# A change to a kernel

A Trainium2 kernel in Tile for eight cores. Each change is traced through the code before it is run; then its result is given, and at the end why.

## The inputs

From the reference program:

~~~python
kernel_name = 'mk_hybrid_d1_jaxref_r8_c690c8'
~~~

The reference program's inputs, by name, type and shape, before any split over the cores:

~~~text
L0_attn_a_x: bfloat16 [1, 1024, 256]
L0_attn_a_Wqkv: bfloat16 [256, 768]
L0_attn_a_Wo: bfloat16 [256, 256]
L0_attn_b_W_c: bfloat16 [256, 64]
L0_attn_b_W_cp: bfloat16 [256, 192]
L0_attn_b_W_qc: bfloat16 [192, 2048]
L0_attn_b_W_qr: bfloat16 [192, 1024]
L0_attn_b_W_kc: bfloat16 [64, 2048]
L0_attn_b_W_kr: bfloat16 [256, 64]
L0_attn_b_W_v: bfloat16 [64, 2048]
L0_attn_b_W_o: bfloat16 [2048, 256]
L0_attn_b_W_idx: bfloat16 [256, 1024]
L0_attn_b_W_gate: bfloat16 [256, 8]
L0_attn_b_W_sq: bfloat16 [128, 128]
L0_attn_b_W_sk: bfloat16 [128, 128]
L0_attn_b_W_sv: bfloat16 [128, 128]
L0_attn_b_W_iout: bfloat16 [128, 256]
L0_ffn_w_fc: bfloat16 [1024, 256]
L0_ffn_w_proj: bfloat16 [256, 1024]
~~~

## The kernel

This version passes the check below.

~~~python
import math
import numpy as np
from concourse import bass, mybir
from concourse.kernels.custom_comms.mesh import tile_mesh_einops_device
A = mybir.AluOpType
F = mybir.ActivationFunctionType
X = mybir.AxisListType.X
bf = mybir.dt.bfloat16
f32 = mybir.dt.float32
CORES = ("core_a", "core_b", "hbm")
GROUPS = [list(range(8))]
NEG = -1.0e30
QB, QEPS = 128.0, 1e-6
def input_shard_spec():
    c = CORES
    return {
        "L0_attn_a_x": (None, c, None),
        "L0_attn_b_W_qc": (None, c),
        "L0_attn_b_W_qr": (None, c),
        "L0_attn_b_W_kc": (None, c),
        "L0_attn_b_W_v": (None, c),
        "L0_attn_b_W_o": (c, None),
        "L0_attn_b_W_idx": (None, c),
        "L0_ffn_w_fc": (c, None),
        "L0_ffn_w_proj": (None, c),
    }
def _rope_tables():
    inv = 1.0 / 10000.0 ** (np.arange(0, 64, 2)[:32].astype(np.float32) / 64)
    fr = np.outer(np.arange(1024, dtype=np.float32), inv)
    cos, sin = np.cos(fr).T, np.sin(fr).T
    c2 = np.concatenate([cos, cos], 0)
    s2 = np.concatenate([-sin, sin], 0)
    t = np.concatenate([c2, s2], 1)
    return np.concatenate([t, t], 0).astype(np.float32)
ET = mybir.EngineType
def kernel(tc, ins, outs):
    nc = tc.nc
    out = outs[0]
    from contextlib import ExitStack
    with ExitStack() as ctx:
        cp = ctx.enter_context(tc.sbuf_pool(name="const", bufs=1))
        wp = ctx.enter_context(tc.sbuf_pool(name="work", bufs=3))
        pp = ctx.enter_context(tc.sbuf_pool(name="probs", bufs=4))
        ps_s = ctx.enter_context(tc.psum_pool(name="ps_s", bufs=2))
        ps_t = ctx.enter_context(tc.psum_pool(name="ps_t", bufs=3))
        ps_o = ctx.enter_context(tc.psum_pool(name="ps_o", bufs=1))
        sched = ExitStack()
        ctx.push(sched)
        sched.enter_context(tc.manual_schedule(engines={ET.PE, ET.Activation, ET.DVE, ET.SP, ET.Pool}))
        P = lambda n: ins["L0_attn_b_" + n][:, :]
        def sb(name, shape, dt=bf):
            return cp.tile(shape, dt, name=name)
        def wt(name, shape, dt=bf, tag=None):
            return wp.tile(shape, dt, name=name, tag=tag or name)
        def mbank(name, shape, dt=f32):
            return ps_t.tile(shape, dt, name=name, tag="t")
        def vcopy(o, i):
            nc.vector.tensor_copy(out=o, in_=i)
        def acopy(o, i, scale=1.0):
            nc.scalar.activation(out=o, in_=i, func=F.Copy, scale=scale)
        def mm(o, l, r, start, stop):
            nc.tensor.matmul(o, lhsT=l, rhs=r, start=start, stop=stop)
        x0 = sb("x0", [128, 256])
        nc.sync.dma_start(out=x0[:], in_=ins["L0_attn_a_x"][0])
        eye_d = nc.inline_tensor(np.eye(128, dtype=np.float32), name="eye128")
        idf = sb("idf", [128, 128], f32)
        nc.scalar.dma_start(out=idf[:], in_=eye_d[:])
        pid = nc.sync.partition_id()
        wq = sb("wq", [128, 2, 3, 32])
        wqkv = ins["L0_attn_a_Wqkv"]
        for j in range(3):
            nc.sync.dma_start(
                out=wq[:, :, j, :],
                in_=wqkv[:, bass.ds(pid * 32 + 256 * j, 32)].rearrange("(k p) c -> p k c", p=128))
        wff = sb("wff", [128, 2, 256])
        nc.scalar.dma_start(out=wff[:, 0, :], in_=ins["L0_ffn_w_fc"][:, :])
        nc.scalar.dma_start(out=wff[:, 1, :].rearrange("p (t o) -> p t o", t=2),
                            in_=ins["L0_ffn_w_proj"].rearrange("(t p) o -> p t o", p=128))
        def load(name, shape, src):
            t = sb(name, shape)
            nc.sync.dma_start(out=t[:], in_=src)
            return t
        wqr0 = load("wqr0", [128, 128], P("W_qr")[0:128, :])
        wqr1 = load("wqr1", [64, 128], P("W_qr")[128:192, :])
        wkr = load("wkr", [128, 2, 64], P("W_kr").rearrange("(k p) c -> p k c", p=128))
        wc = load("wc", [128, 2, 64], P("W_c").rearrange("(k p) c -> p k c", p=128))
        wqc0 = load("wqc0", [128, 256], P("W_qc")[0:128, :])
        wqc1 = load("wqc1", [64, 256], P("W_qc")[128:192, :])
        wkc = load("wkc", [64, 256], P("W_kc"))
        wv = load("wv", [64, 256], P("W_v"))
        wcp = load("wcp", [128, 2, 192], P("W_cp").rearrange("(k p) c -> p k c", p=128))
        woa = load("woa", [128, 2, 256], ins["L0_attn_a_Wo"].rearrange("(k p) c -> p k c", p=128))
        wo = load("wo", [128, 2, 256], P("W_o").rearrange("(h p) c -> p h c", p=128))
        wg = load("wg", [128, 2, 8], P("W_gate").rearrange("(k p) c -> p k c", p=128))
        rope_d = nc.inline_tensor(_rope_tables(), name="ropetab")
        rope_v = rope_d.rearrange("p (a t) -> p a t", a=2)
        rto = sb("rto", [128, 2, 128], f32)
        nc.sync.dma_start(out=rto[:], in_=rope_v[:, :, bass.ds(pid * 128, 128)])
        rt = sb("rt", [128, 2, 1024], f32)
        nc.sync.dma_start(out=rt[:], in_=rope_v)
        widx = load("widx", [128, 2, 128], P("W_idx").rearrange("(k p) c -> p k c", p=128))
        wsm = sb("wsm", [128, 4, 128])
        for j, n in enumerate(["W_sq", "W_sk", "W_sv"]):
            nc.sync.dma_start(out=wsm[:, j, :], in_=P(n))
        nc.sync.dma_start(out=wsm[:, 3, :], in_=P("W_iout")[:, 0:128])
        own_d = nc.inline_tensor(np.tile(np.arange(64, dtype=np.float32), (8, 1)), name="ownid")
        own8 = sb("own8", [8, 8], f32)
        nc.sync.dma_start(out=own8[:], in_=own_d[:, bass.ds(pid * 8, 8)])
        tok_d = nc.inline_tensor(np.arange(1, 129, dtype=np.float32).reshape(128, 1), name="tokid")
        tok = sb("tok", [128, 1], f32)
        nc.sync.dma_start(out=tok[:], in_=tok_d[:])
        zero = sb("zero", [128, 512])
        nc.vector.memset(zero[:], 0.0)
        onesf = sb("onesf", [128, 128], f32)
        nc.vector.memset(onesf[:], 1.0)
        mhalf = sb("mhalf", [128, 1], f32)
        nc.vector.memset(mhalf[:], -0.5)
        sgn = sb("sgn", [128, 4], f32)
        nc.vector.memset(sgn[:, 0:2], 1.0)
        nc.vector.memset(sgn[:, 2:4], -1.0)
        onesb = sb("onesb", [128, 128])
        nc.vector.memset(onesb[:], 1.0)
        wqp = sb("wqp", [128, 2, 2, 4, 32])
        nc.vector.memset(wqp[:], 0.0)
        va = sb("va", [128, 8, 2, 17])
        nc.vector.memset(va[:], 1.0)
        kpack = sb("kpack", [128, 322])
        nc.vector.memset(kpack[:, 320:322], 1.0)
        mrow = sb("mrow", [128, 1024])
        nc.gpsimd.memset(mrow[:], 0.0)
        nc.gpsimd.affine_select(out=mrow[:, 896:1024], in_=mrow[:, 896:1024], pattern=[[-1, 128]],
                                compare_op=A.is_ge, fill=NEG, base=0, channel_multiplier=1)
        qz = [sb("qz0", [128, 1024]), sb("qz1", [128, 1024])]
        for t in qz:
            nc.gpsimd.memset(t[:], 0.0)
        kTa = sb("kTa", [128, 1024])
        nc.vector.memset(kTa[64:128, :], 0.0)
        nc.vector.memset(kTa[64:65, :], 1.0)
        idb = sb("idb", [128, 128])
        vcopy(idb[:], idf[:])
        def sbank(name, shape, dt=f32):
            return ps_s.tile(shape, dt, name=name, tag="s")
        def tbank(name, shape, dt=f32):
            return ps_t.tile(shape, dt, name=name, tag="t")
        def warm(n, bank=tbank, cols=512):
            t = bank("warm", [128, cols])
            for _ in range(n):
                mm(t[:], zero[:, 0:128], zero[:, 0:cols], True, True)
        warm(9)
        def meanvar(x_ap, nm):
            st = wt(nm + "s", [128, 6], f32, "bns")
            nc.vector.bn_stats(out=st[:], in_=x_ap)
            mv = wt(nm + "mv", [128, 2], f32, "mv")
            nc.vector.bn_aggr(out=mv[:], in_=st[:])
            return mv
        def rsqrt(v_ap, eps, nm, c=1.0):
            t = wt(nm + "e", [128, 1], f32, "rse")
            nc.vector.tensor_scalar(out=t[:], in0=v_ap, scalar1=c, scalar2=eps, op0=A.mult, op1=A.add)
            r = wt(nm + "r", [128, 1], f32, "rsr")
            nc.gpsimd.tensor_tensor(out=r[:], in0=t[:], in1=mhalf[:], op=A.pow)
            return r
        def transposes(pt, src, n):
            for j in range(n):
                nc.tensor.transpose(pt[:, j, :], in_=src(j), identity=idb[:])
        def gather(dst, src, pat, stream=None):
            tile_mesh_einops_device(tc, dst, src, repeat=pat, replica_groups=GROUPS, stream=stream)
        mv = meanvar(x0[:], "ln0")
        r0 = rsqrt(mv[:, 1:2], 1e-5, "ln0")
        xn = sb("xn", [128, 256])
        nc.vector.tensor_scalar(out=xn[:], in0=x0[:], scalar1=mv[:, 0:1], scalar2=r0[:], op0=A.subtract, op1=A.mult)
        pt = mbank("ptx", [128, 2, 128], bf)
        transposes(pt, lambda j: xn[:, j * 128:(j + 1) * 128], 2)
        xT = sb("xT", [128, 2, 128])
        vcopy(xT[:], pt[:])
        warm(6)
        xTall = sb("xTall", [128, 8, 2, 128])
        gather(xTall[:], xT[:], "R p k t -> S p R k t")
        gsum = sb("gsum", [128, 2], f32)
        for j in range(2):
            junk = wt("gj", [128, 256])
            nc.scalar.activation(out=junk[:], in_=wff[:, j, :], func=F.Abs, accum_out=gsum[:, j:j + 1])
        gsall = sb("gsall", [128, 8, 2], f32)
        gather(gsall[:], gsum[:], "R p k -> S p R k", "b")
        for j in range(2):
            nc.vector.tensor_scalar_mul(
                out=wqp[:, :, j, 0:2, 0:16],
                in0=wq[:, :, j, :].rearrange("p k (h c) -> p k h c", h=2), scalar1=0.25 if j == 0 else 1.0)
        gam = sb("gam", [128, 3, 2], f32)
        gfc, gpj = gam[:, 0, 0:1], gam[:, 0, 1:2]
        tlo = sb("tlo", [128, 2, 256]); thi = sb("thi", [128, 2, 256])
        wpk = sb("wpk", [128, 512])
        wall = sb("wall", [128, 8, 512])
        fills = []
        held = []
        def filler(pe=None, post=None):
            fills.append((pe, post))
        def step():
            while held:
                held.pop()()
            if fills:
                pe, post = fills.pop(0)
                if pe:
                    pe()
                if post:
                    held.append(post)
        hold = {}
        def g_pe():
            gst = wt("gst", [128, 2], f32)
            nc.vector.reduce_sum(out=gst[:], in_=gsall[:].rearrange("p r k -> p k r"), axis=X)
            hold["g"] = mbank("pg", [128, 2])
            mm(hold["g"][:], onesf[:], gst[:], True, True)
        def g_post():
            acopy(gam[:, 0, :], hold["g"][:], 1.0 / 262144)
            nc.gpsimd.tensor_scalar(out=gam[:, 1, :], in0=gam[:, 0, :], scalar1=1e-6, scalar2=0.5, op0=A.add, op1=A.mult)
            nc.gpsimd.tensor_scalar(out=gam[:, 2, :], in0=gam[:, 0, :], scalar1=1e-6, scalar2=-0.5, op0=A.add, op1=A.mult)
            for j in range(2):
                nc.gpsimd.tensor_scalar(out=thi[:, j, :], in0=wff[:, j, :], scalar1=gam[:, 1, j:j + 1], scalar2=None, op0=A.is_gt)
                nc.gpsimd.tensor_scalar(out=tlo[:, j, :], in0=wff[:, j, :], scalar1=gam[:, 2, j:j + 1], scalar2=None, op0=A.is_lt)
            nc.gpsimd.tensor_tensor(out=thi[:], in0=thi[:], in1=tlo[:], op=A.subtract)
        def t_pe():
            hold["t"] = mbank("ptw", [128, 4, 128], bf)
            transposes(hold["t"], lambda j: thi[:, j // 2, (j % 2) * 128:(j % 2) * 128 + 128], 4)
        def t_post():
            vcopy(wpk[:], hold["t"][:].rearrange("p a b -> p (a b)"))
            gather(wall[:], wpk[:], "R p c -> S p R c", "b")
        sc = 1.0 / math.sqrt(192.0)
        wqT = sb("wqT", [128, 2, 320])
        R0 = sb("R0", [128, 384]); R1 = sb("R1", [64, 384])
        wcpT0 = sb("wcpT0", [128, 2, 128]); wcpT1 = sb("wcpT1", [64, 2, 128])
        wqa = sb("wqa", [128, 2, 384])
        wka = sb("wka", [128, 2, 4, 64])
        wcd = sb("wcd", [128, 2, 2, 64])
        wvo = sb("wvo", [128, 256])
        wvoall = sb("wvoall", [128, 8, 256])
        def ropecols(a, b, src, nh):
            s = src.rearrange("p (h d two) -> p h two d", h=nh, two=2)
            nc.gpsimd.tensor_copy(out=a.rearrange("p (h two d) -> p h two d", h=nh, two=2), in_=s)
            b = b.rearrange("p (h two d) -> p h two d", h=nh, two=2)
            nc.gpsimd.tensor_copy(out=b[:, :, 0, :], in_=s[:, :, 1, :])
            nc.gpsimd.tensor_copy(out=b[:, :, 1, :], in_=s[:, :, 0, :])
        def f_pool():
            ropecols(R0[:, 128:256], R0[:, 256:384], wqr0[:], 2)
            ropecols(R1[:, 128:256], R1[:, 256:384], wqr1[:], 2)
            for k in range(2):
                ropecols(wka[:, k, 0, :], wka[:, k, 2, :], wkr[:, k, :], 1)
            nc.gpsimd.tensor_copy(out=wka[:, :, 1, :], in_=wka[:, :, 0, :])
            nc.gpsimd.tensor_copy(out=wka[:, :, 3, :], in_=wka[:, :, 2, :])
            for d in range(2):
                nc.gpsimd.tensor_copy(out=wcd[:, :, d, :], in_=wc[:])
            nc.gpsimd.tensor_copy(out=widxf[:], in_=widx[:])
            nc.gpsimd.tensor_tensor(out=wof[:], in0=wo[:, 0, :], in1=wo[:, 1, :], op=A.add)
        def f_wqT():
            pt = hold["wqT"] = tbank("pwt", [128, 2, 320], bf)
            for h in range(2):
                hs = slice(h * 128, h * 128 + 128)
                nc.tensor.transpose(pt[:, h, 0:128], in_=wqc0[:, hs], identity=idb[:])
                nc.tensor.transpose(pt[:, h, 128:192], in_=wqc1[:, hs], identity=idb[0:64, 0:64])
                nc.tensor.transpose(pt[:, h, 192:256], in_=wkc[:, hs], identity=idb[0:64, 0:64])
                nc.tensor.transpose(pt[:, h, 256:320], in_=wv[:, hs], identity=idb[0:64, 0:64])
        def f_R():
            pr = hold["R"] = tbank("pr", [128, 256])
            for h in range(2):
                o = (1 - h) * 64
                mm(pr[:, o:o + 64], wqT[:, h, 0:128], wqT[:, h, 192:256], True, True)
                mm(pr[0:64, 128 + o:192 + o], wqT[:, h, 128:192], wqT[:, h, 192:256], True, True)
        def f_R_post():
            acopy(R0[:, 0:128], hold["R"][:, 0:128])
            acopy(R1[:, 0:128], hold["R"][0:64, 128:256])
        def f_cpT():
            pt = hold["cp"] = tbank("pcp", [128, 2, 2, 128], bf)
            for k in range(2):
                nc.tensor.transpose(pt[:, 0, k, :], in_=wcp[:, k, 0:128], identity=idb[:])
                nc.tensor.transpose(pt[0:64, 1, k, :], in_=wcp[:, k, 128:192], identity=idb[:])
        def f_cpT_post():
            acopy(wcpT0[:], hold["cp"][:, 0])
            acopy(wcpT1[:], hold["cp"][0:64, 1])
        def f_wqa(k):
            pr = hold["qa"] = mbank("pr2", [128, 384])
            mm(pr[:], wcpT0[:, k, :], R0[:], True, False)
            mm(pr[:], wcpT1[:, k, :], R1[:], False, True)
        def f_wvo():
            pr = hold["vo"] = mbank("pr3", [128, 256])
            for h in range(2):
                mm(pr[h * 64:h * 64 + 64, :], wqT[:, h, 256:320], wo[:, h, :], True, True)
        wsT = sb("wsT", [128, 3, 128])
        BT = sb("BT", [128, 128], f32)
        GT = sb("GT", [128, 128], f32)
        GW = sb("GW", [128, 256], f32)
        widxf = sb("widxf", [128, 2, 128], f32)
        wof = sb("wof", [128, 256], f32)
        widxT = sb("widxT", [128, 2, 128], f32)
        WB = sb("WB", [128, 2, 128], f32)
        def f_sp0():
            hold["s0"] = tbank("psw", [128, 5, 128], bf)
            transposes(hold["s0"], lambda j: wsm[:, j, :] if j < 3 else widx[:, j - 3, :], 5)
        def f_sp0_post():
            acopy(wsT[:], hold["s0"][:, 0:3, :])
            acopy(widxT[:], hold["s0"][:, 3:5, :])
        def f_wb():
            hold["wb"] = tbank("pwb", [128, 2, 128])
            for k in range(2):
                mm(hold["wb"][:, k, :], widxT[:, k, :], BT[:], True, True)
        def f_sp1():
            pr = hold["s1"] = mbank("psb", [128, 256])
            mm(pr[:, 0:128], wsT[:, 1, :], wsT[:, 0, :], True, True)
            mm(pr[:, 128:256], wsm[:, 3, :], wsT[:, 2, :], True, True)
        def f_sp1_post():
            acopy(BT[:], hold["s1"][:, 0:128], 1.0 / math.sqrt(128.0))
            acopy(GT[:], hold["s1"][:, 128:256], 0.125)
        def f_sp2():
            hold["s2"] = mbank("psg", [128, 256])
            mm(hold["s2"][:], GT[:], wof[:], True, True)
        def attention(order, qn, kn, kblk, dv, vaug, orow, post, mode, augq=None):
            units = [(t, h) for t in order for h in range(2)]
            n = len(units)
            S, SM, NM, PR, PT, PS = {}, {}, {}, {}, {}, {}
            ND = {}
            po = {}
            later = None
            def e_s(i):
                t, h = units[i]
                S[i] = ps_s.tile([128, 1024], f32, name="s", tag="s")
                nk = (t + 1) * 128
                for c in range(0, nk, 512):
                    w = min(512, nk - c)
                    mm(S[i][:, c:c + w], qn(t, h), kn(h, c // 512, w), True, True)
            def e_max(i):
                t, h = units[i]
                nk = (t + 1) * 128
                if mode(t, h) == "T":
                    SM[i] = wt("smb", [128, 1024], bf)
                    NM[i] = wt("nmb", [128, 1], bf)
                else:
                    SM[i] = wt("sm", [128, 1024], f32)
                    NM[i] = wt("nm", [128, 1], f32)
                nc.vector.tensor_tensor_reduce(out=SM[i][:, 0:nk], in0=S.pop(i)[:, 0:nk], in1=mrow[:, 1024 - nk:],
                                               scale=-1.0, scalar=-NEG, op0=A.add, op1=A.min, accum_out=NM[i][:])
                if augq is None and i >= 4 and mode(t, h) == "T":
                    ND[i] = wt("ndb", [128, 128], bf)
                    nc.gpsimd.tensor_tensor(out=ND[i][:], in0=mrow[:, 896:1024], in1=NM[i][:].to_broadcast([128, 128]),
                                            op=A.add)
            def e_aug(i):
                t, h = units[i]
                if augq is None or t < 4:
                    return
                pa = mbank("pa", [1, 128])
                mm(pa[:], NM[i][:], idb[:], True, True)
                acopy(augq(t, h), pa[:])
            def e_st(i, b):
                t, h = units[i]
                if mode(t, h) != "T" or b > t:
                    return
                w = min(4, t + 1 - b)
                p = ps_t.tile([128, 4, 128], f32, name="st", tag="t")
                aug = augq is not None and t >= 4
                nd = i in ND and b + w == t + 1
                m = 0 if aug else w - nd
                if m:
                    nc.tensor.matmul(p[:, 0:m, :], lhsT=NM[i][:].to_broadcast([128, 128]),
                                     rhs=idb[:].unsqueeze(1).to_broadcast([128, m, 128]), start=True, stop=False,
                                     skip_group_check=True)
                for kb in range(b, b + w):
                    nc.tensor.matmul(p[:, kb - b, :], lhsT=kblk(kb, h), rhs=qn(t, h), start=m == 0 and kb == b,
                                     stop=(kb == b + w - 1 and kb != t), skip_group_check=True)
                if b + w == t + 1:
                    nc.tensor.matmul(p[:, t - b, :], lhsT=ND[i][:] if nd else mrow[:, 896:1024], rhs=idb[:], start=False,
                                     stop=True, skip_group_check=True)
                PT.setdefault(i, []).append(p)
            def e_exp(i):
                t, h = units[i]
                if mode(t, h) == "T":
                    return
                nk = (t + 1) * 128
                PR[i] = wt("pr_", [128, 1024])
                nc.scalar.activation(out=PR[i][:, 0:nk], in_=SM.pop(i)[:, 0:nk], func=F.Exp, bias=NM.pop(i)[:], scale=-1.0)
            def e_t(i):
                t, h = units[i]
                if mode(t, h) == "T":
                    PS[i] = pp.tile([128, 8, 128], bf, name="pT", tag="pT")
                    for b, p in zip(range(0, t + 1, 4), PT.pop(i)):
                        w = min(4, t + 1 - b)
                        nc.scalar.activation(out=PS[i][:, b:b + w, :], in_=p[:, 0:w, :], func=F.Exp)
                    return
                PT[i] = ps_t.tile([128, 8, 128], bf, name="pt", tag="t")
                p = PR.pop(i)
                transposes(PT[i], lambda j: p[:, j * 128:(j + 1) * 128], t + 1)
            def e_ev(i):
                t, h = units[i]
                if mode(t, h) == "T":
                    return
                PS[i] = pp.tile([128, 8, 128], bf, name="pT", tag="pT")
                (acopy if mode(t, h) == "A" else vcopy)(PS[i][:, 0:t + 1, :], PT.pop(i)[:, 0:t + 1, :])
            def e_pv(i):
                t, h = units[i]
                if h == 0:
                    po[t] = (ps_s if t == order[-1] else ps_o).tile([128, 2, dv + 1], f32, name="po",
                                                                    tag="s" if t == order[-1] else "o")
                p = PS.pop(i)
                for kb in range(t + 1):
                    mm(po[t][:, h, :], p[:, kb, :], vaug(kb, h), kb == 0, kb == t)
            def e_norm(i):
                t, h = units[i]
                if h == 0:
                    return
                rc = wt("rc", [128, 2, 1], f32)
                nc.vector.reciprocal(out=rc[:], in_=po[t][:, :, dv:dv + 1])
                nc.vector.tensor_tensor(out=orow(t), in0=po.pop(t)[:, :, 0:dv], in1=rc[:].to_broadcast([128, 2, dv]),
                                        op=A.mult)
                if later is None:
                    post(t)
                else:
                    later.append(t)
            stages = [(e_s, 0), (e_t, 3), (e_ev, 4), (lambda i: e_st(i, 0), 2), (e_exp, 2), (lambda i: e_st(i, 4), 2),
                      (e_pv, 5), (e_max, 1), (e_norm, 6)]
            if augq is not None:
                stages = [(e_s, 0), (e_t, 4), (e_aug, 2), (lambda i: e_st(i, 0), 3), (lambda i: e_st(i, 4), 3),
                          (e_pv, 6), (e_max, 1), (e_norm, 7)]
            st = lambda i: (e_st(i, 0), e_st(i, 4))
            for i in range(n + 1):
                while augq is not None and held:
                    held.pop()()
                for f, lag in stages:
                    if 0 <= i - lag < n:
                        f(i - lag)
                step()
            if augq is None:
                e_t(n - 2)
            else:
                st(n - 2)
                e_t(n - 3)
                e_pv(n - 5)
            st(n - 1)
            if augq is not None:
                e_t(n - 2)
            later = []
            e_norm(n - 5)
            e_pv(n - 4)
            step()
            e_t(n - 1)
            e_pv(n - 3)
            e_norm(n - 3)
            post(later.pop(0))
            e_pv(n - 2)
            e_pv(n - 1)
            step()
            e_norm(n - 1)
            warm(1, sbank)
            post(later.pop(0))
            warm(1, sbank)
            post(later.pop(0))
        def proj(half):
            cs = slice(half * 512, half * 512 + 512)
            p = {}
            for j in (1, 0):
                p[j] = (ps_t if half else ps_s).tile([128, 512], f32, name="pq", tag="t" if half else "s")
                for k in range(2):
                    mm(p[j][:], wqp[:, k, j].rearrange("p a b -> p (a b)"), xTall[:, half * 4:half * 4 + 4, k, :], k == 0, k == 1)
            (acopy if half else vcopy)(kTa[0:64, cs], p[1][0:64, :])
            acopy(qz[0][0:32, cs], p[0][0:32, :])
            (acopy if half else vcopy)(qz[1][32:64, cs], p[0][32:64, :])
        pvh = {}
        def v_half(b):
            def pe():
                pv = pvh[b] = mbank("pv", [128, 4, 32])
                for t in range(4):
                    for k in range(2):
                        mm(pv[:, t, :], xTall[:, b + t, k, :], wq[:, k, 2, :], k == 0, k == 1)
            def post():
                acopy(va[:, b:b + 4, :, 0:16], pvh[b][:].rearrange("p t (h c) -> p t h c", h=2))
            filler(pe, post)
        oa = sb("oa", [128, 8, 32])
        proj(0)
        proj(1)
        filler()
        filler()
        v_half(0)
        v_half(4)
        filler(g_pe, g_post)
        filler(None, f_pool)
        for _ in range(7):
            filler()
        filler(t_pe, t_post)
        ORDER = [1, 3, 5, 7, 6, 4, 2, 0]
        attention(ORDER,
                  lambda t, h: qz[h][:, t * 128:t * 128 + 128],
                  lambda h, c, w: kTa[:, c * 512:c * 512 + w],
                  lambda kb, h: kTa[:, kb * 128:kb * 128 + 128],
                  16, lambda kb, h: va[:, kb, h, :],
                  lambda t: oa[:, t, :].rearrange("p (h c) -> p h c", h=2), lambda t: None,
                  lambda t, h: "T", lambda t, h: qz[h][64:65, t * 128:t * 128 + 128])
        while fills or held:
            step()
        warm(3)
        nc.scalar.preload_act_table(F.Gelu)
        sched.close()
        ctx.enter_context(tc.manual_schedule(engines={ET.PE, ET.Activation, ET.DVE, ET.SP}))
        oaall = sb("oaall", [128, 8, 32])
        tile_mesh_einops_device(tc, oaall[:], oa[:], rearrange="R p S c -> S p R c", replica_groups=GROUPS)
        oT = sb("oT", [128, 2, 128])
        oa2 = oaall[:].rearrange("p r c -> p (r c)")
        pt = sbank("pto", [128, 2, 128], bf)
        transposes(pt, lambda j: oa2[:, j * 128:(j + 1) * 128], 2)
        vcopy(oT[:], pt[:])
        px = sbank("px", [128, 256])
        for k in range(2):
            mm(px[:], oT[:, k, :], woa[:, k, :], k == 0, k == 1)
        x1 = sb("x1", [128, 256], f32)
        CL = (QB - QEPS) / QB
        def ffn(px, res, x, dst, nm, before, after):
            ex0 = wt(nm + "ex0", [128, 2], f32, "ex0")
            nc.vector.tensor_tensor_reduce(out=x[:], in0=px, in1=res, scale=1.0, scalar=NEG, op0=A.add, op1=A.max,
                                           accum_out=ex0[:, 0:1])
            st = wt(nm + "s", [128, 6], f32, "bns")
            nc.vector.bn_stats(out=st[:], in_=x[:])
            jk0 = wt(nm + "jk0", [128, 256], bf, "jk0")
            nc.vector.tensor_scalar(out=jk0[:], in0=x[:], scalar1=-1.0, scalar2=None, op0=A.mult, op1=A.max,
                                    accum_out=ex0[:, 1:2])
            mv = wt(nm + "mv", [128, 2], f32, "mv")
            nc.vector.bn_aggr(out=mv[:], in_=st[:])
            sg0 = wt(nm + "sg0", [128, 2], f32, "sg0")
            nc.vector.tensor_scalar(out=sg0[:], in0=sgn[:, 1:3], scalar1=mv[:, 0:1], scalar2=-1.0, op0=A.mult, op1=A.mult)
            r12 = rsqrt(mv[:, 1:2], 1e-11, nm + "1", c=1.0 + 1e-6)
            am = wt(nm + "am", [128, 1], f32, "am")
            nc.vector.tensor_tensor_reduce(out=sg0[:], in0=sg0[:], in1=ex0[:], scale=1.0, scalar=0.0, op0=A.add, op1=A.max,
                                           accum_out=am[:])
            s1 = wt(nm + "s1", [128, 1], f32, "s1")
            nc.gpsimd.tensor_tensor(out=s1[:], in0=r12[:], in1=gfc, op=A.mult)
            nc.gpsimd.tensor_tensor(out=s1[:], in0=s1[:], in1=am[:], op=A.mult)
            qa = wt(nm + "qa", [128, 1], f32, "qa")
            nc.vector.reciprocal(out=qa[:], in_=am[:])
            y = wt(nm + "y", [128, 256], bf, "y")
            nc.vector.tensor_scalar(out=y[:], in0=x[:], scalar1=mv[:, 0:1], scalar2=qa[:], op0=A.subtract, op1=A.mult)
            before()
            def clip(o, i):
                nc.vector.tensor_scalar(out=o, in0=i, scalar1=-CL, scalar2=CL, op0=A.max, op1=A.min)
            pt = sbank("pty", [128, 2, 128], bf)
            transposes(pt, lambda j: y[:, j * 128:(j + 1) * 128], 2)
            yT = wt(nm + "yT", [128, 2, 128], bf, "yT")
            clip(yT[:], pt[:])
            gl = wt(nm + "g", [128, 1024], bf, "gl")
            gs = wt(nm + "gs", [128, 2], f32, "gsum")
            ex = wt(nm + "ex", [128, 4], f32, "ex")
            jk = wt(nm + "jk", [128, 1024], bf, "jk")
            nm2 = wt(nm + "m2", [128, 1], f32, "m2")
            for n in range(2):
                ns = slice(n * 512, n * 512 + 512)
                ph = ps_s.tile([128, 512], f32, name=nm + "h", tag="s")
                for k in range(2):
                    mm(ph[:], yT[:, k, :], wall[:, 4 * n:4 * n + 4, k * 128:k * 128 + 128], k == 0, k == 1)
                nc.scalar.activation(out=gl[:, ns], in_=ph[:], func=F.Gelu, scale=s1[:], accum_out=gs[:, n:n + 1])
                nc.vector.tensor_scalar(out=jk[:, ns], in0=gl[:, ns], scalar1=1.0, scalar2=None, op0=A.mult, op1=A.max,
                                        accum_out=ex[:, n:n + 1])
                if n == 1:
                    nc.vector.tensor_scalar(out=nm2[:], in0=gs[:, 0:1], scalar1=gs[:, 1:2], scalar2=-1.0 / 1024,
                                            op0=A.add, op1=A.mult)
                nc.vector.tensor_scalar(out=jk[:, ns], in0=gl[:, ns], scalar1=-1.0, scalar2=None, op0=A.mult, op1=A.max,
                                        accum_out=ex[:, 2 + n:3 + n])
            sq = wt(nm + "sq", [128, 1], f32, "sq")
            jk2 = wt(nm + "jk2", [128, 1024], bf, "jk2")
            nc.scalar.activation(out=jk2[:], in_=gl[:], func=F.Square, bias=nm2[:], accum_out=sq[:])
            after()
            sg = wt(nm + "sg", [128, 4], f32, "sg")
            nc.vector.tensor_scalar(out=sg[:], in0=sgn[:], scalar1=nm2[:], scalar2=None, op0=A.mult)
            am2 = wt(nm + "am2", [128, 1], f32, "am2")
            nc.vector.tensor_tensor_reduce(out=sg[:], in0=sg[:], in1=ex[:], scale=1.0, scalar=0.0, op0=A.add, op1=A.max,
                                           accum_out=am2[:])
            qa2 = wt(nm + "qa2", [128, 1], f32, "qa2")
            nc.vector.reciprocal(out=qa2[:], in_=am2[:])
            y2 = wt(nm + "y2", [128, 1024], bf, "y2")
            y2T = wt(nm + "y2T", [128, 8, 128], bf, "y2T")
            pj = ps_o.tile([128, 256], f32, name=nm + "pj", tag="o")
            pts = []
            for g in range(2):
                nc.vector.tensor_scalar(out=y2[:, g * 512:g * 512 + 512], in0=gl[:, g * 512:g * 512 + 512], scalar1=nm2[:],
                                        scalar2=qa2[:], op0=A.add, op1=A.mult)
                pt = sbank(nm + "pt", [128, 4, 128], bf)
                transposes(pt, lambda j: y2[:, (4 * g + j) * 128:(4 * g + j + 1) * 128], 4)
                pts.append(pt)
            s2 = wt(nm + "s2", [128, 1], f32, "s2")
            nc.gpsimd.tensor_scalar(out=s2[:], in0=sq[:], scalar1=1.0 / 1024, scalar2=1e-6, op0=A.mult, op1=A.add)
            nc.gpsimd.tensor_tensor(out=s2[:], in0=s2[:], in1=mhalf[:], op=A.pow)
            nc.gpsimd.tensor_tensor(out=s2[:], in0=s2[:], in1=gpj, op=A.mult)
            nc.gpsimd.tensor_tensor(out=s2[:], in0=s2[:], in1=am2[:], op=A.mult)
            for g in range(2):
                clip(y2T[:, 4 * g:4 * g + 4, :], pts[g][:])
                for k in range(4 * g, 4 * g + 4):
                    mm(pj[:], y2T[:, k, :], wall[:, k, 256:512], k == 0, k == 7)
            nc.vector.scalar_tensor_tensor(out=dst[:], in0=pj[:], scalar=s2[:], in1=x[:], op0=A.mult, op1=A.add)
        x2 = sb("x2", [128, 256], f32)
        def before1():
            f_cpT()
            f_wqT()
            f_cpT_post()
            acopy(wqT[:], hold["wqT"][:])
            warm(4, sbank)
        def after1():
            nc.scalar.preload_act_table(F.Exp)
            warm(4, sbank)
            f_R()
            f_sp0()
            f_wvo()
            warm(2, sbank)
            f_R_post()
            f_sp0_post()
            acopy(wvo[:], hold["vo"][:])
        ffn(px[:], x0[:], x1, x2, "f1", before1, after1)
        gather(wvoall[:], wvo[:], "R p c -> S p R c", "b")
        for h in range(2):
            f_wqa(h)
            acopy(wqa[:, h, :], hold["qa"][:], sc)
        f_sp1()
        f_sp1_post()
        warm(5, sbank)
        mv = meanvar(x2[:], "ln3")
        r3 = rsqrt(mv[:, 1:2], 1e-5, "ln3")
        x3h = sb("x3h", [128, 256])
        nc.vector.tensor_scalar(out=x3h[:], in0=x2[:], scalar1=mv[:, 0:1], scalar2=r3[:], op0=A.subtract, op1=A.mult)
        pt = sbank("ptx3", [128, 2, 128], bf)
        transposes(pt, lambda j: x3h[:, j * 128:(j + 1) * 128], 2)
        x3T = sb("x3T", [128, 2, 128])
        vcopy(x3T[:], pt[:])
        x3all = sb("x3all", [128, 8, 2, 128])
        gather(x3all[:], x3T[:], "R p k t -> S p R k t")
        pk = ps_s.tile([128, 512], f32, name="pk", tag="s")
        for j, w in enumerate((wka[:, :, 0:2, :], wka[:, :, 2:4, :], wcd[:])):
            w = w.rearrange("p k d c -> p k (d c)")
            for k in range(2):
                mm(pk[:, j * 128:j * 128 + 128], w[:, k, :], x3T[:, k, :], k == 0, k == 1)
        for k in range(2):
            mm(pk[:, 384:448], x3T[:, k, :], wc[:, k, :], k == 0, k == 1)
        t1 = wt("t1k", [128, 128], f32)
        nc.vector.tensor_tensor(out=t1[:], in0=pk[:, 0:128], in1=rto[:, 0, :], op=A.mult)
        t2 = wt("t2k", [128, 128], f32)
        nc.vector.tensor_tensor(out=t2[:], in0=pk[:, 128:256], in1=rto[:, 1, :], op=A.mult)
        nc.vector.tensor_tensor(out=kpack[0:64, 0:128], in0=t1[0:64, :], in1=t2[0:64, :], op=A.add)
        nc.vector.tensor_tensor(out=kpack[64:128, 128:256], in0=t1[64:128, :], in1=t2[64:128, :], op=A.add)
        acopy(kpack[64:128, 0:128], pk[64:128, 256:384])
        acopy(kpack[0:64, 128:256], pk[0:64, 256:384])
        acopy(kpack[:, 256:320], pk[:, 384:448])
        kall = sb("kall", [128, 8, 322])
        gather(kall[:], kpack[:], "R p f -> S p R f", "b")
        x3f = sb("x3f", [128, 256], f32)
        nc.vector.tensor_scalar(out=x3f[:], in0=x2[:], scalar1=mv[:, 0:1], scalar2=r3[:], op0=A.subtract, op1=A.mult)
        x3l = sb("x3l", [128, 256])
        nc.vector.tensor_tensor(out=x3l[:], in0=x3f[:], in1=x3h[:], op=A.subtract)
        f_sp2()
        f_wb()
        acopy(GW[:], hold["s2"][:])
        acopy(WB[:], hold["wb"][:])
        warm(2, sbank)
        pt = mbank("ptl", [128, 2, 128], bf)
        transposes(pt, lambda j: x3l[:, j * 128:(j + 1) * 128], 2)
        x3lT = sb("x3lT", [128, 2, 128])
        acopy(x3lT[:], pt[:])
        qT = [sb("qT0", [128, 1024]), sb("qT1", [128, 1024])]
        pqa = ps_s.tile([128, 2, 512], f32, name="pqa", tag="s")
        pqs = {(0, j): pqa[:, j, :] for j in range(2)}
        pqs[0, 2] = tbank("pq", [128, 512])[:]
        def q_pe(half, j):
            if half:
                pqs[half, j] = tbank("pq", [128, 512])[:]
            o = (128, 256, 0)[j]
            for k in range(2):
                mm(pqs[half, j], wqa[:, k, o:o + 128], x3all[:, half * 4:half * 4 + 4, k, :], k == 0, k == 1)
        qt = {}
        def q_mul(half, j, lo=0, hi=512):
            if (half, j) not in qt:
                qt[half, j] = wt("t%d" % (j + 1), [128, 512], bf)
            o = half * 512
            nc.vector.tensor_tensor(out=qt[half, j][:, lo:hi], in0=pqs[half, j][:, lo:hi], in1=rt[:, j, o + lo:o + hi], op=A.mult)
        def q_add(half, h, lo=0, hi=512):
            r = slice(h * 64, h * 64 + 64)
            o = half * 512
            (nc.gpsimd if h and o + lo else nc.vector).tensor_tensor(out=qT[h][r, o + lo:o + hi], in0=qt[half, 0][r, lo:hi], in1=qt[half, 1][r, lo:hi], op=A.add)
        def q_lat(half, lo=0, hi=512):
            for h in range(2):
                r = slice(64 - h * 64, 128 - h * 64)
                acopy(qT[h][r, half * 512 + lo:half * 512 + hi], pqs[half, 2][r, lo:hi])
        for j in range(3):
            q_pe(0, j)
        pg = mbank("pgate", [8, 128])
        for i, src in enumerate((x3T, x3lT)):
            for k in range(2):
                mm(pg[:], wg[:, k, :], src[:, k, :], i == 0 and k == 0, i == 1 and k == 1)
        gown = sb("gown", [8, 128], f32)
        warm(1, lambda name, shape: ps_o.tile(shape, f32, name=name, tag="o"))
        q_lat(0, 0, 256)
        acopy(gown[:], pg[:])
        q_lat(0, 256, 512)
        for j in range(2):
            q_mul(0, j, 0, 256)
        for h in range(2):
            q_add(0, h, 0, 256)
        for j in range(2):
            q_mul(0, j, 256, 512)
        topl = sb("topl", [8, 8], f32)
        cand = sb("cand", [8, 8, 8], f32)
        lix = sb("lix", [8, 8], mybir.dt.uint32)
        def s0():
            nc.vector.max(out=topl[:], in_=gown[:])
            gather(cand[:], topl[:], "R p t -> S p R t", "b")
        cand2 = cand[:].rearrange("p r t -> p (r t)")
        lif = sb("lif", [8, 8], f32)
        top = sb("top", [8, 8], f32)
        tix = sb("tix", [8, 8], mybir.dt.uint32)
        hit = sb("hit", [8, 8, 8], f32)
        slot = sb("slot", [8, 8], f32)
        dg = sb("dg", [8, 8, 8], f32)
        oh = sb("oh", [128, 64], f32)
        selp = sb("selp", [128, 8, 2, 8], f32)
        selall = sb("selall", [128, 8, 2, 8], f32)
        selx = sb("selx", [128, 2, 8], f32)
        selsu = sb("selsu", [128, 2, 8], f32)
        sel, su = selsu[:, 0, :], selsu[:, 1, :]
        smx = sb("smx", [8, 1], f32)
        sp = sb("sp", [8, 8], f32)
        sl = sb("sl", [8, 1], f32)
        zz = sb("zz", [128, 8], f32)
        zs = sb("zs", [128, 1], f32)
        iosum = sb("iosum", [128, 2], f32)
        dio = sb("dio", [128, 2, 128])
        def s1():
            nc.vector.max(out=top[:], in_=cand2)
            nc.vector.max_index(out=lix[:], in_max=topl[:], in_values=gown[:])
            nc.vector.max_index(out=tix[:], in_max=top[:], in_values=cand2)
        def s2():
            nc.vector.tensor_tensor(out=hit[:], in0=tix[:].unsqueeze(2).to_broadcast([8, 8, 8]),
                                    in1=own8[:].unsqueeze(1).to_broadcast([8, 8, 8]), op=A.is_equal)
            nc.vector.tensor_scalar_add(out=lif[:], in0=lix[:], scalar1=1.0)
            nc.gpsimd.tensor_tensor(out=hit[:], in0=hit[:], in1=lif[:].unsqueeze(1).to_broadcast([8, 8, 8]), op=A.mult)
        def s3():
            nc.vector.reduce_sum(out=slot[:], in_=hit[:], axis=X)
            nc.gpsimd.tensor_tensor(out=dg[:], in0=slot[:].unsqueeze(1).to_broadcast([8, 8, 8]),
                                    in1=idf[0:8, 0:8].unsqueeze(2).to_broadcast([8, 8, 8]), op=A.mult)
        def s5():
            hold["x"] = mbank("pix", [128, 64])
            mm(hold["x"][:], onesf[0:8, :], dg[:].rearrange("p a b -> p (a b)"), True, True)
        def s5p():
            nc.vector.tensor_scalar(out=oh[:], in0=hold["x"][:], scalar1=tok[:], scalar2=None, op0=A.is_equal)
        def s6():
            hold["l"] = mbank("psl", [128, 128])
            for k in range(2):
                mm(hold["l"][:, k * 64:k * 64 + 64], x3f[:, k * 128:k * 128 + 128], oh[:], True, True)
        def s6p():
            acopy(selp[:].rearrange("p s k i -> p k s i"), hold["l"][:].rearrange("p (k s i) -> p k s i", k=2, s=8))
            tile_mesh_einops_device(tc, selall[:], selp[:], rearrange="R p S k i -> S p R k i", replica_groups=GROUPS,
                                    stream="b")
        def s7():
            nc.vector.reduce_sum(out=selx[:], in_=selall[:].rearrange("p r k i -> p k i r"), axis=X)
        def s8():
            hold["i"] = mbank("pi", [128, 2, 8])
            for j, w in enumerate((widxf, WB)):
                for k in range(2):
                    mm(hold["i"][:, j, :], w[:, k, :], selx[:, k, :], k == 0, k == 1)
        def s10():
            hold["S"] = mbank("pS", [8, 8])
            mm(hold["S"][:], sel, su, True, True)
        def s10p():
            nc.vector.reduce_max(out=smx[:], in_=hold["S"][:], axis=X, negate=True)
            nc.scalar.activation(out=sp[:], in_=hold["S"][:], func=F.Exp, bias=smx[:], accum_out=sl[:])
        def s11():
            nc.vector.reciprocal(out=sl[:], in_=sl[:])
        def s12():
            hold["w"] = mbank("pw", [128, 8])
            mm(hold["w"][:], sl[:].to_broadcast([8, 128]), sp[:], True, True)
        def s12p():
            nc.vector.tensor_tensor(out=zz[:], in0=hold["w"][:], in1=sel, op=A.mult)
            nc.vector.reduce_sum(out=zs[:], in_=zz[:], axis=X)
        def s13():
            hold["io"] = mbank("pio", [128, 2])
            for k in range(2):
                mm(hold["io"][:, k:k + 1], GW[:, k * 128:k * 128 + 128], zs[:], True, True)
        def s13p():
            vcopy(obT[:, :, 64:66], hold["io"][:].unsqueeze(1).to_broadcast([128, 8, 2]))
        def s14():
            nc.vector.reduce_sum(out=iosum[:], in_=oball[:, :, 64:66].rearrange("p r c -> p c r"), axis=X)
            for j in range(2):
                nc.vector.tensor_scalar(out=dio[:, j, :], in0=idb[:], scalar1=iosum[:, j:j + 1], scalar2=None, op0=A.mult)
        qa32 = sb("qa32", [128, 512], f32)
        def q_mul_pool():
            qt[1, 0] = wt("t1", [128, 512], bf)
            acopy(qa32[:], pqs[1, 0])
            nc.gpsimd.tensor_tensor(out=qt[1, 0][:], in0=qa32[:], in1=rt[:, 0, 512:1024], op=A.mult)
        filler(lambda: (q_pe(1, 0), q_add(0, 0, 256, 512), q_add(0, 1, 256, 512)), lambda: (s0(), q_mul_pool()))
        filler(lambda: q_pe(1, 1), lambda: q_mul(1, 1))
        filler(lambda: q_pe(1, 2), lambda: (q_lat(1), q_add(1, 0), q_add(1, 1), s1(), s2()))
        gap = (None, None)
        for pe, post in (gap, (s3, None), (s5, s5p), gap, (s6, s6p), gap, gap, (s7, None),
                         (s8, lambda: vcopy(selsu[:], hold["i"][:])), gap, gap,
                         (s10, lambda: (s10p(), s11())), gap, (s12, s12p), gap, (s13, s13p)):
            filler(pe, post)
        ob = sb("ob", [128, 8, 128])
        obT = sb("obT", [128, 8, 66], f32)
        obTb = obT[:].bitcast(bf)
        group = []
        def post(t):
            group.append(t)
            if len(group) == 2 or t in (0, 2):
                ts = sorted(group)
                group.clear()
                while held:
                    held.pop()()
                pt = mbank("pob", [128, len(ts), 128], bf)
                transposes(pt, lambda j: ob[:, ts[j], :], len(ts))
                acopy(obTb[:, ts[0]:ts[-1] + 1:2, 0:128], pt[:])
        KT = [kall[:, :, 0:128], kall[:, :, 128:256]]
        attention(ORDER, lambda t, h: qT[h][:, t * 128:t * 128 + 128],
                  lambda h, c, w: KT[h][:, c * 4:c * 4 + w // 128, :],
                  lambda kb, h: KT[h][:, kb, :],
                  64, lambda kb, h: kall[:, kb, 256:321],
                  lambda t: ob[:, t, :].rearrange("p (h c) -> p h c", h=2), post, lambda t, h: "V" if t == 6 else "T")
        while fills or held:
            step()
        oball = sb("oball", [128, 8, 66], f32)
        tile_mesh_einops_device(tc, oball[:], obT[:], rearrange="R p S t -> S p R t", replica_groups=GROUPS)
        nc.scalar.preload_act_table(F.Gelu)
        warm(5)
        px = sbank("px3", [128, 256])
        oballb = oball[:].bitcast(bf)
        for r in range(8):
            nc.tensor.matmul(px[:], lhsT=oballb[:, r, 0:128], rhs=wvoall[:, r, :], start=(r == 0), stop=False,
                             skip_group_check=True)
        s14()
        for j in range(2):
            nc.tensor.matmul(px[:, j * 128:j * 128 + 128], lhsT=onesb[:], rhs=dio[:, j, :], start=False, stop=(j == 1),
                             skip_group_check=True)
        x3 = sb("x3", [128, 256], f32)
        x4 = sb("x4", [128, 256])
        ffn(px[:], x2[:], x3, x4, "f2", lambda: warm(10), lambda: warm(10, sbank))
        fin = sb("fin", [128, 8, 256])
        ov = out[0].rearrange("(r p) f -> p r f", p=128)
        for i, eng in enumerate((nc.sync, nc.scalar)):
            ps = slice(i * 64, i * 64 + 64)
            gather(fin[ps], x4[ps], "R p c -> S p R c", "b" if i else None)
            eng.dma_start(out=ov[ps], in_=fin[ps])
~~~

## The check

Each version is built for the chip and then run in the instruction-level simulator with its race detector on. The run must end, and the outputs must be finite and agree with the reference within bounds. A version can fail by a data race, a semaphore race, a deadlock, NaN or inf, wrong values, a read of memory that it has not written, or a refusal by the build. The simulator fills memory that was never written with NaN and refuses most reads of bytes that still belong to an earlier tile. Tile gives a tile its slot at its first write; tiles of one tag take their slots in the order in which the code first writes them, while other ready work may be reordered; a deadlock over slots is found when the kernel is built.

## Change 1, to the kernel above

~~~diff
--- before.py
+++ after.py
@@ -808,7 +808,7 @@
                   lambda h, c, w: KT[h][:, c * 4:c * 4 + w // 128, :],
                   lambda kb, h: KT[h][:, kb, :],
                   64, lambda kb, h: kall[:, kb, 256:321],
-                  lambda t: ob[:, t, :].rearrange("p (h c) -> p h c", h=2), post, lambda t, h: "V" if t == 6 else "T")
+                  lambda t: ob[:, t, :].rearrange("p (h c) -> p h c", h=2), post, lambda t, h: "V" if t in (4, 6) and not h else "T")
         while fills or held:
             step()
         oball = sb("oball", [128, 8, 66], f32)
~~~

### Trace

1. The diff has one hunk, the mode lambda of the second `attention` call. "V" held for t == 6 with both heads; it now holds for t in (4, 6) with h == 0. This touches the path of three units, and through them PSUM tag "t" (ps_t, 3 slots), SBUF tag "pT" (pp, 4 slots), and the work tags sm/nm/smb/nmb/ndb/pr_. No shape or index expression changes.

2. Unit numbers follow from ORDER = [1,3,5,7,6,4,2,0]: t=7 is units 6 and 7, t=6 is 8 and 9, t=4 is 10 and 11. The V units were 8 and 9 and become 8 and 10. Unit 9 becomes T and unit 10 becomes V.

3. Are the values still the same? Unit 9 in T takes bf16 `NM`, and ND is made since `augq is None and i >= 4`. Its e_st tiles are b=0 w=4 and b=4 w=3, with `nd` true on the second, so ND supplies the mask plus NM for the diagonal block. Unit 10 in V exponentiates SM with scale -1 and bias NM over nk=640 columns, and transposes t+1=5 blocks. Both give exp(S - max), and the ones column of `kall` divides the scale out. This closes.

4. Do all stages of unit 10 run? e_exp(10) is at tick 12, e_t at 13, e_ev at 14 and e_pv at 15, all inside range(17). The explicit tail calls concern later units and e_norm(11). Closed.

5. Slots of tag "t", tick 11: `e_t(8)` writes PT8, then e_st(9) writes 9a and 9b, so three are live. The step filler here is s8 (fillers count f0 at tick 0, s5 at 5, s6 at 7, s8 at 11), which needs a fourth tile, `pi`. A slot comes from e_t(9) on ScalarE or e_ev(8) on VectorE, both in tick 12. Neither stands behind a user of `pi`: its vcopy to selsu is held until the step of tick 12. PS9 and PS8 find pT slots, since PS4 and PS5 went with e_pv at ticks 9 and 10. The matmul waits but no cycle arises.

6. Tick 12: e_t(9) reads 9a and 9b, e_ev(8) reads PT8, and e_st(10) returns at once for V. The held post reads `pi`. All of tag "t" can be free by the end of this tick.

7. Tick 13: e_t(10) writes PT10. e_ev(9) returns. e_st(11), t=4, writes 11a (w=4) and 11b (w=1). Three slots are live. Then e_norm(7) calls post(7), since `later is None`. The group was cleared at tick 9 after t=1 and 3, so it now holds [5,7], length 2, and `pt = mbank("pob", ...)` is transposed: a fourth tile of tag "t".

8. Who can free a slot for pob? 11a and 11b are read by e_t(11) in tick 14 on ScalarE. PT10 is read by e_ev(10) in tick 14, a vcopy on VectorE.

9. Is the ScalarE route open? post issues `acopy(obTb[...], pt[:])` in tick 13, on ScalarE, ahead of e_t(11). `manual_schedule` names ET.Activation, so code order is kept. That acopy waits for the pob transposes, and those wait for the slot. e_t(11) therefore cannot free 11a or 11b first.

10. Is the VectorE route open? e_ev(10) needs PT10 (written by TensorE before pob) and a slot for PS10 in tag "pT". Stage order puts `(e_t, 3)` before `(e_ev, 4)`, so in tick 14 PS11 is first written by e_t(11) ahead of PS10. Tiles of one tag take first writes in code order, so PS10 waits for PS11's first write. That write stands behind the acopy of pob on ScalarE. The ring is: pob transposes, e_ev(10), e_t(11), acopy of pob, pob transposes. Free space in pT does not help, because the order alone holds PS10 back.

11. Does the old schedule contain this ring? With V at 8 and 9, PT9 is written at tick 12 and read by e_ev(9) at tick 13 before e_st(11). At pob only 11a and 11b are live, and pob takes the third slot. The ring is new.

12. Later places such as tick 14's 12a and pS, and the tail's [4,6] group, come after the ring. The f32 `sm` and bf16 `smb` tags each keep 3 slots and short lives. No unwritten read was found, since every PR and PT popped is set by the same mode test, and ND is read only where `i in ND`.

13. The only fault found is the slot cycle at tick 13. It depends on fixed engine order and tag order, not on timing, so it holds on every schedule. The build is expected to report a deadlock before any value is computed.

Verdict before the run: it deadlocks (chance of passing: 9 in 100).

### Result

The version deadlocked.

~~~text
concourse.bass_interp.DeadlockException: Deadlock detected!
Tile pob_1391 (needed by I-1392, InstMatmult from kernel.py::164) is waiting for a slot of tag 't' of pool 'ps_t' (bufs=3); all of that tag's slots are held by pt_1360, st_1366, st_1372.
If the tiles on a line above must be live at the same time, raise bufs= for their tag or give some of them another tag.
Core 0, ins I-1393, InstMatmult from kernel.py::164 deadlocked waiting for instruction I-1392, InstMatmult from kernel.py::164 to start in instruction I-1393
Core 0, ins I-1394, InstActivation from kernel.py::60 deadlocked waiting for instruction I-1393, InstMatmult from kernel.py::164 to complete in instruction I-1394
Core 0, ins I-1394, InstActivation from kernel.py::60 deadlocked waiting for instruction I-1392, InstMatmult from kernel.py::164 to complete in instruction I-1394
Core 0, ins I-1396, InstMatmult from kernel.py::62 deadlocked waiting for instruction I-1393, InstMatmult from kernel.py::164 to start in instruction I-1396
Core 0, ins I-1398, InstActivation from kernel.py::382 deadlocked waiting for instruction I-1394, InstActivation from kernel.py::60 to start in instruction I-1398
Core 0, ins I-1399, InstActivation from kernel.py::382 deadlocked waiting for instruction I-1398, InstActivation from kernel.py::382 to start in instruction I-1399
Core 0, ins I-1401, InstTensorCopy from kernel.py::58 deadlocked waiting for instruction I-1398, InstActivation from kernel.py::382 to start in instruction I-1401
Core 0, ins I-1403, InstMatmult from kernel.py::359 deadlocked waiting for instruction I-1392, InstMatmult from kernel.py::164 to start in instruction I-1403
Core 0, ins I-1403, InstMatmult from kernel.py::359 deadlocked waiting for instruction I-1396, InstMatmult from kernel.py::62 to start in instruction I-1403
Core 0, ins I-1404, InstMatmult from kernel.py::363 deadlocked waiting for instruction I-1403, InstMatmu
~~~

## Trying a fix

Steps 7 to 10 found it: `pob_1391` waits for PT10 (`pt_1360`) or unit 11's `st_1366` and `st_1372`. I-1401 is `e_ev(10)`, held behind I-1398, `e_t(11)`, by tag "pT" order. Writing PS10 ahead of PS11 lets VectorE free PT10 and keeps the new modes.

~~~diff
--- before.py
+++ after.py
@@ -411,5 +411,5 @@
                 else:
                     later.append(t)
-            stages = [(e_s, 0), (e_t, 3), (e_ev, 4), (lambda i: e_st(i, 0), 2), (e_exp, 2), (lambda i: e_st(i, 4), 2),
+            stages = [(e_s, 0), (e_ev, 4), (e_t, 3), (lambda i: e_st(i, 0), 2), (e_exp, 2), (lambda i: e_st(i, 4), 2),
                       (e_pv, 5), (e_max, 1), (e_norm, 6)]
             if augq is not None:
~~~

PS10 now precedes PS11, so `e_ev(10)` needs nothing behind pob; its copy frees PT10. Tag "pT" has four slots and PS6 is finished at tick 11. At tick 11, `pi` can get PT8's slot from `e_ev(8)`; 12a and pS follow the pob copy and `e_t(11)`. No engine's own order changes, because ScalarE and VectorE issue the swapped stages. The remaining risk is an overlooked cycle or a value bound for unit 9 or 10. Chance of passing: 91 in 100.

The patched version passed the check.

The run confirms that `PS[10]` before `PS[11]` breaks the ring, and no later slot cycle appeared in the build and no race or wrong value in the simulator; the patched version was not run on a chip. "ScalarE and VectorE issue the swapped stages" is false for "V" units: their `e_t` transposes run on TensorE. No engine's own order changes all the same, since `e_ev` shares an engine with neither form of `e_t`. The patch cures the fault and keeps both modes. `PS[11]` now follows `PS[10]`; a separate tag in `e_ev`, untested, is another place.

## Why change 1 failed

The check's text gives the deciding rule: tiles of one tag are first written in code order, so a free slot does not help a tile whose turn has not come. Before the change, `e_t(10)` and `e_ev(9)`, both issued in tick 13 ahead of pob, released the tiles of units 10 and 9, and pob had a slot beside unit 11's two.

On a chip. The build stops while the instructions are being ordered, so no program exists and nothing reaches a chip.

The trace in hindsight. The forecast was right, and steps 7 to 10 decided it. One count is false: step 1 says that three units change path, but only units 9 and 10 do, as step 2 says; nothing later rests on it. Step 9 rested on `manual_schedule` keeping code order on ScalarE; the message bears this out, with the first exp of `e_t(11)` waiting for the acopy of pob to start. Step 10's first-write order shows in the vcopy's wait for that exp. Step 5 closed the tick 11 wait for `pi` by reading. Step 12 left the later places untraced because they come after the ring; the patched version ran through all of them and passed.

To carry over. When a change moves which units of a software pipeline take another path, recount the live tiles of the shared PSUM tag tick by tick, including the occasional `post` tile. At least one holder must be freed without the newcomer: its reader is issued ahead of the newcomer's writer and reader where it shares an engine with them, or on another engine that can still proceed, and the reader's own output tile is not behind a blocked one in tag order.
